# A change to a kernel

A Trainium2 kernel in raw Bass. Each change is traced through the code before it is run; then its result is given, and at the end why.

## The inputs

From the reference program:

~~~python
kernel_name = 'mk_adaln_attn_ffn_d2_seqx_r8_00ec2e'
~~~

The reference program's inputs, by name, type and shape:

~~~text
x: float32 [4, 256, 256]
fside_BxSxS_0: float32 [4, 256, 256]
cond_512: float32 [4, 64]
L0_cond_w: float32 [256]
L0_cond_u: float32 [256]
L0_attn_Wq: float32 [256, 256]
L0_attn_bq: float32 [256]
L0_attn_Wk: float32 [256, 256]
L0_attn_bk: float32 [256]
L0_attn_Wv: float32 [256, 256]
L0_attn_bv: float32 [256]
L0_attn_Wo: float32 [256, 256]
L0_attn_bo: float32 [256]
L0_cond2_w: float32 [256]
L0_cond2_u: float32 [256]
L0_ffn_W1: float32 [1024, 256]
L0_ffn_b1: float32 [1024]
L0_ffn_W2: float32 [256, 1024]
L0_ffn_b2: float32 [256]
L1_cond_w: float32 [256]
L1_cond_u: float32 [256]
L1_attn_Wq: float32 [256, 256]
L1_attn_Wk: float32 [256, 256]
L1_attn_Wv: float32 [256, 256]
L1_attn_Wb: float32 [256, 16]
L1_attn_bb: float32 [16]
L1_attn_Wo: float32 [256, 256]
L1_cond2_w: float32 [256]
L1_cond2_u: float32 [256]
L1_ffn_wg: float32 [256, 8]
L1_ffn_fc1_w: float32 [8, 256, 1024]
L1_ffn_fc1_b: float32 [8, 1024]
L1_ffn_fc2_w: float32 [8, 1024, 256]
L1_ffn_fc2_b: float32 [8, 256]
~~~

## The kernel

This version passes the check below. Parts that the changes do not touch are left out, as marked.

~~~python
from contextlib import ExitStack
import numpy as np
import concourse.bass as bass
from concourse import mybir
F32 = mybir.dt.float32
F32R = mybir.dt.float32r
BF16 = mybir.dt.bfloat16
I32 = mybir.dt.int32
ALU = mybir.AluOpType
ACT = mybir.ActivationFunctionType
AX = mybir.AxisListType
P = 128
B, T, D = 4, 256, 256
N = B * T
CT = D // P
H = 16
HD = D // H
HALF = HD // 2
QT = T // P
VW = HD + 1
NW = 2
NV = 3
GH = 4
NG = H // GH
NGS = (H // GH, 3 * H // GH)
HID = 1024
MT = HID // P
E = 8
CAP = 2 * N // E
TD = 64
NT = N // P
BLK = 32
NB = P // BLK
NS = T // BLK
HQ = 4
Q4 = H // HQ
QP = Q4 // 2
KG = 9
KP = 8
NK = 3
VB = Q4 * HD + Q4
RUNS_Q = ((0, 1), (0, 2), (1, 3), (0, 1))
RUNS_K = ((0, 2), (0, 2), (0, 1), (2, 3))
SROWS = sum(hi - lo for lo, hi in RUNS_Q) * HD
MROWS = SROWS + 2
MASKED = -1e30
NO_KEY = 1e20
TWO_BF16_ONES = float(np.array([0x3F803F80], np.uint32).view(np.float32)[0])
EXP30 = float(np.exp(np.float32(30.0)))
ROUND = 12582912.0
QMAX = 7.0
THRESHOLD = 0.05
SCORE_SCALE = 1.0 / HD ** 0.5
PRODUCTS = ((0, 0), (0, 1), (1, 0))
RINGS = {
    ("proj", 0): ("big", ("act", "dve")), ("proj", 1): ("mid", ("dve",)), ("vproj", None): ("mid", ("act", "dve")),
    ("scores", 0): ("big", ("dve",)), ("scores", 1): ("mid", ("dve",)),
    ("probs", 0): ("big", ("act",)), ("probs", 1): ("mid", ("act",)),
    ("kscores", None): ("mid", ("act",)), ("kdiag", None): ("mid", ("act",)), ("kprobs", None): ("mid", ("act",)),
    ("pv", 0): ("big", ("act",)), ("pv", 1): ("mid", ("act",)),
    ("otr", 0): ("big", ("dve",)), ("otr", 1): ("mid", ("dve",)),
    ("oT", 0): ("big", ("act",)), ("oT", 1): ("mid", ("act",)),
    ("wo", 0): ("big", ("dve",)), ("wo", 1): ("mid", ("dve",)),
    ("fc1", None): ("big", ("act",)), ("fc2", None): ("big", ("act",)),
    ("count", None): ("mid", ("act",)), ("ytok", None): ("mid", ("act",)), ("xtok", None): ("mid", ("act",)), ("dispT", None): ("small", ("dve",)),
    ("up", None): ("duo", ("dve",)), ("down", None): ("rest", ("dve",)),
    ("max", None): ("small", ("act",)), ("kmax", None): ("small", ("act",)),
    ("solve", None): ("small", ("dve",)),
    ("route", None): ("mid", ("dve",)), ("rank", None): ("small", ("dve",)),
    ("slots", None): ("small", ("dve",)), ("gates", None): ("small", ("dve",)),
}
BANKS = {"big": ((0, 1, 2), (3, 4, 5)), "mid": ((0,), (1,), (2,), (3,)), "small": ((6,), (7,)),
         "duo": ((0, 1), (3, 4)), "rest": ((2,), (5,))}
def ring_of(step):
    if (step[0], None) in RINGS:
        return RINGS[step[0], None]
    return RINGS.get((step[0], step[1] if len(step) > 1 else None))
def group_blocks(g):
    return (7,) if g < 2 else ((0, 6), (1, 5), (2, 4))[g // 2 - 1] if g < 8 else (3,)
def group_heads(g):
    return (0, Q4) if g == 8 else (g % 2 * QP, g % 2 * QP + QP)
def later_blocks(g):
    return ((0,), (1, 6), (2, 5), (3, 4))[g // 2]
def score_heads(j):
    t, r = divmod(j, 3)
    return (4 * t, 4 * t + 4) if r == 2 else (4 * t + 2 * r, 4 * t + 2 * r + 2)
def spread(chain, ahead):
    o = []
    for i, unit in enumerate(chain):
        o += [unit] + ahead[i * len(ahead) // len(chain):(i + 1) * len(ahead) // len(chain)]
    return o
def first_layer():
    units = [(0, 2), (1, 0), (0, 3), (1, 1), (2, 0), (2, 1), (1, 2), (3, 0), (2, 2), (1, 3), (3, 1), (2, 3), (3, 2), (3, 3)]
    stream = [("wkv", *units[0])]
    for i, unit in enumerate(units):
        stream += [("wkv", *units[i + 1])] if i + 1 < len(units) else []
        stream += [("back", *unit), ("weigh", *unit)]
    stream = iter(stream)
    order, vector = [], []
    def both(*steps):
        order.extend(steps)
        vector.extend(steps)
    def others(*steps):
        order.extend(steps)
    def vec(*steps):
        vector.extend(steps)
    def recur(n=1):
        for _ in range(n):
            step = next(stream)
            both(step)
            if step[0] == "wkv":
                both(("scale", *step[1:]))
    both(("keys", 0), ("values", 0), ("wkv", 0, 0), ("scale", 0, 0), ("keys", 1), ("back", 0, 0), ("weigh", 0, 0), ("gate", 0, 0))
    both(("values", 1), ("wkv", 0, 1), ("scale", 0, 1), ("back", 0, 1))
    others(("proj", 0, 0))
    vec(("proj", 0, 0))
    both(("largest", 0), ("split", 0, 0), ("weigh", 0, 1), ("gate", 0, 1), ("keys", 2), ("keys", 3), ("values", 2))
    recur(1)
    others(("proj", 0, 1))
    both(("values", 3), ("largest", 1))
    vec(("proj", 0, 1))
    both(("scores", 0, 0, 0), ("limit", 0), ("limit", 1))
    recur(1)
    both(("scores", 0, 0, 1), ("split", 0, 1), ("scores", 0, 0, 2))
    recur(1)
    both(("scores", 0, 0, 3), ("minus", 0, 0), ("max", 0, 0), ("ternary", 0))
    recur(1)
    for b in range(B):
        nxt, third, last = b + 1 < B, b + 2 < B, b - 1
        if third:
            both(("gate", 0, b + 2))
        both(("probs", 0, b, 0))
        if nxt:
            both(("scores", 0, b + 1, 0))
        if b:
            both(("oT", 0, last))
        recur()
        both(("probs", 0, b, 1))
        if nxt:
            both(("scores", 0, b + 1, 1))
        if third:
            others(("proj", 0, b + 2))
        if b:
            others(("wo", 0, last))
        recur()
        if third:
            vec(("proj", 0, b + 2))
        if b:
            vec(("wo", 0, last))
            both(("gate", 1, last))
        else:
            both(("ternary", 1))
        both(("probs", 0, b, 2))
        if nxt:
            both(("scores", 0, b + 1, 2))
        recur()
        both(("probs", 0, b, 3))
        if nxt:
            both(("scores", 0, b + 1, 3), ("minus", 0, b + 1))
        if b:
            others(("fc1", last, 0), ("fc1", last, 1))
        if nxt:
            others(("max", 0, b + 1))
        if third:
            both(("split", 0, b + 2))
        recur()
        recur()
        both(("pv", 0, b))
        if b == 0:
            both(("alpha", 0), ("alpha", 1))
        recur()
        if b:
            others(("fc2", last))
        others(("otr", 0, b))
        recur()
        if b:
            vec(("fc2", last))
        vec(("otr", 0, b))
        if b < B - 1:
            recur()
    last = B - 1
    both(("oT", 0, last))
    recur(2)
    both(("wo", 0, last), ("gate", 1, last))
    others(("fc1", last, 0), ("fc1", last, 1), ("fc2", last))
    for step in stream:
        both(step)
        if step[0] == "wkv":
            both(("scale", *step[1:]))
    vec(("fc2", last))
    both(("quant",))
    return order, vector
def make_order():
    def groups(kind, layer, b):
        n = {"kscores": KG, "kprobs": KP}.get(kind, NGS[layer])
        return [(kind, layer, b, j) for j in range(n)]
    o = first_layer()[0]
    def vproj(b):
        return [("vproj", b, 0), ("vproj", b, 1)]
    def pv(b):
        return [("pv", 1, b, 0), ("pv", 1, b, 1)]
    def otr(b):
        return [[("otr", 1, b, 0)], [("otr", 1, b, 1)]]
    def keys_then_queries(b):
        return [("proj", 1, b, 1), ("split", 1, b, 1), ("proj", 1, b, 0), ("split", 1, b, 0)]
    o += [("requant", 0), ("gate", 2, 0)] + keys_then_queries(0) + [("qload", 0)] + vproj(0) + [("requant", 1), ("gate", 2, 1)]
    o += keys_then_queries(1) + [("qload", 1)] + vproj(1) + [("requant", 2), ("requant", 3), ("gate", 2, 2)]
    o += groups("kscores", 1, 0) + [("kmax", 1, 0)] + groups("scores", 1, 0)[:6] + [("kdiag", 0, 0), ("kdiag", 0, 1), ("den", 0), ("blocks", 0)]
    o += groups("kprobs", 1, 0) + groups("scores", 1, 0)[6:] + [("minus", 1, 0), ("max", 1, 0)]
    o += groups("kscores", 1, 1) + [("kmax", 1, 1)] + keys_then_queries(2)
    o += [("kdiag", 1, 0), ("kdiag", 1, 1), ("den", 1), ("blocks", 1)] + groups("kprobs", 1, 1) + groups("probs", 1, 0) + [("qload", 2)] + vproj(2)
    def one_each(steps):
        return [[step] for step in steps]
    def queries(b):
        return one_each(groups("scores", 1, b)) + [[("minus", 1, b), ("max", 1, b)]]
    def out(b):
        return [[("oT", 1, b)], [("wo", 1, b), ("gate", 3, b)]]
    p1, p2, p3 = (one_each(groups("probs", 1, b)) for b in range(1, B))
    def inverted(b):
        return one_each(groups("kscores", 1, b)) + [[("kmax", 1, b)]], [[("kdiag", b, 0)], [("kdiag", b, 1), ("den", b), ("blocks", b)]]
    (k2, d2), (k3, d3) = inverted(2), inverted(3)
    ahead = [k2 + [[("gate", 2, 3)], [("proj", 1, 3, 1), ("split", 1, 3, 1)]] + d2 + [[("proj", 1, 3, 0), ("split", 1, 3, 0)]] + one_each(vproj(3))
             + queries(1),
             k3 + otr(0) + d3 + p1[:4] + [[("oT", 1, 0)]] + p1[4:8] + out(0)[1:] + p1[8:] + [[("qload", 3)]] + queries(2),
             otr(1) + p2[:4] + [[("oT", 1, 1)]] + p2[4:8] + out(1)[1:] + p2[8:]
             + queries(3),
             otr(2) + p3[:4] + [[("oT", 1, 2)]] + p3[4:8] + out(2)[1:] + p3[8:]]
    for b in range(B):
        solve = [[("inverse", b), ("solve", b, 0, 0), ("solve", b, 0, 1)]]
        for s in range(1, NS):
            solve += [[(kind, b, s - (kind == "update"), half) for half in range(2)] for kind in ("update", "solve")]
        o += sum(spread(solve, ahead[b]), [])
        if b + 2 < B:
            o += groups("kprobs", 1, b + 2)[:6]
        else:
            o += [("route", i) for i in range(B - 1) if b == B - 1] + [("count",)] * (b == B - 1)
        o += pv(b)
        if b + 2 < B:
            o += groups("kprobs", 1, b + 2)[6:]
    last = sum(out(B - 1), [])
    o += [("wfirst", 0, 0), ("otr", 1, B - 1, 0), ("otr", 1, B - 1, 1), ("wsplit", 0, 0), last[0], ("wfirst", 0, 1)] + last[1:]
    o += [("wfirst", 1, 0), ("wsplit", 0, 1), ("route", B - 1)] + [("ytok", i) for i in range(B)] + [("xtok", i) for i in range(B)]
    o += [("wfirst", 1, 1), ("choice", 0), ("choice", 1), ("rank", 0), ("rank", 1), ("onehot", 0), ("slots", 0), ("gather", 0)]
    o += [("wsplit", 1, 0), ("weights",), ("dispT", 0), ("gates", 0), ("up", 0, 0), ("onehot", 1), ("onehot", 2), ("slots", 1), ("gather", 1)]
    o += [("slots", 2), ("gather", 2), ("hsplit", 0, 0), ("up", 0, 1), ("wsplit", 1, 1), ("dispT", 1), ("onehot", 3), ("slots", 3)]
    for e in range(E - 2):
        o += [("hsplit", e, 1), ("wsplit", e + 2, 0), ("up", e + 1, 0), ("dispT", e + 2)]
        more = [("gather", e + 3)] if e + 3 < E else []
        o += more + [("hsplit", e + 1, 0), ("down", e, 0), ("down", e, 1)] + [("onehot", n) for n in range(e + 4, min(E, e + 5))]
        o += [("wsplit", e + 2, 1), ("up", e + 1, 1)] + [("slots", n) for n in range(e + 4, min(E, e + 5))]
    o += [("hsplit", E - 2, 1), ("up", E - 1, 0), ("hsplit", E - 1, 0), ("down", E - 2, 0), ("down", E - 2, 1), ("up", E - 1, 1),
          ("hsplit", E - 1, 1), ("down", E - 1, 0), ("down", E - 1, 1)]
    return o
ORDER = make_order()
def lag(order):
    o, held, solving = [], [], False
    for step in order:
        if step[0] == "den":
            o += held
            held = []
        chain = step[0] in ("inverse", "update", "solve", "den", "blocks")
        if step[0] == "inverse":
            solving = True
        if solving and not chain:
            if step[0:2] == ("gate", 2):
                o.append(step)
                continue
            if step[0] == "minus" or step[0] == "kscores" and step[3] == KG - 1:
                o += held + [step]
                held = []
                continue
# ... lines 272 to 279 left out
        if step[0] in ("update", "solve") and step[-1] == 1 or not solving:
# ... lines 281 to 283 left out
DVE_ORDER = lag(first_layer()[1] + ORDER[len(first_layer()[0]):])
assert all([s for s in DVE_ORDER if s[0] == k] == [s for s in ORDER if s[0] == k]
           for k in ("wkv", "weigh", "gate", "minus", "split"))
assert [s for s in DVE_ORDER if ring_of(s) and ring_of(s)[0] == "big" and "dve" in ring_of(s)[1]] == \
    [s for s in ORDER if ring_of(s) and ring_of(s)[0] == "big" and "dve" in ring_of(s)[1]]
def count_rings():
    seen = {r: 0 for r in BANKS}
    freed = {(r, s, e): 0 for r in BANKS for s in range(len(BANKS[r])) for e in ("act", "dve")}
    last = {}
    out = {}
    for step in ORDER:
# ... lines 295 to 298 left out
        n = seen[ring]
        slot = n % len(BANKS[ring])
        before = {}
        for bank in BANKS[ring][slot]:
            before.update(last.get(bank, {}))
        seen[ring] += 1
        after = {}
# ... lines 306 to 312 left out
USE = count_rings()
NUMBER = {}
for _step in ORDER:
    NUMBER[_step] = sum(1 for s in NUMBER if s[0] == _step[0])
CONSTS = {"ident": P, "tri": P, "ones": P, "cos": T, "sin": CT * T, "masks": 4 * P, "rev": E,
          "trash": 2 * NT}
CONST_W = sum(CONSTS.values())
CONST_AT = {}
# ... lines 321 to 324 left out
COLS = {"w": 4 * CT, "u": 4 * CT, "bq": CT, "bk": CT, "bo": CT, "b1": MT, "b2": CT, "fb1": E * MT}
COL_W = sum(COLS.values())
COL_AT = {}
# ... lines 328 to 331 left out
PARTS_W = 2 * 2 * (CT * HID + MT * D + MT * CAP + CT * CAP)
def program(nc, d):
    with ExitStack() as ctx:
        def sem(name):
            return ctx.enter_context(nc.semaphore(name))
        words = (nc.sbuf_usable_end - nc.sbuf_base) // 4 - 16
        with nc.sbuf_tensor("arena", [P, words], F32) as arena:
            pass
        ctx.enter_context(nc.sbuf_tensor("below_parts", [P, words - PARTS_W], F32))
        psum = ctx.enter_context(nc.psum_tensor("psum", [P, 8, 512], F32))
        top = [0]
        def take(n, at=None):
            if at is None:
                at, top[0] = top[0], top[0] + n
                assert top[0] <= words, (top[0], words)
            return arena[:, at:at + n]
        def v3(ap, a):
            return ap.rearrange("p (a b) -> p a b", a=a)
# ... lines 350 to 356 left out
        QK, KQ, QK_STRICT, KQ_STRICT = range(4)
# ... lines 358 to 365 left out
        G = [v3(take(CT * N), CT) for _ in range(2)]
# ... lines 367 to 387 left out
        otok = v3(take(QT * D), QT)
        oT = v3(take(CT * T), CT)
        mnegs = {k: take(QT * H) for k in ("max", "kmax")}
        mparts = {k: take(QT * H).bitcast(BF16) for k in ("max", "kmax")}
        mT = [take(P // 2).bitcast(BF16) for _ in range(2)]
        rec = take(QT * H)
# ... lines 394 to 419 left out
        def oraw(layer, b):
            return v3(oraw0 if layer == 0 else invT[b % 2], 4)
# ... lines 422 to 436 left out
        def parts_of(name, rows, n):
            return [[ctx.enter_context(nc.sbuf_tensor(f"{name}_{which}_parts{i}", [P, rows, n], F32R))
                     for which in ("first", "second")] for i in range(2)]
# ... lines 440 to 442 left out
        w_parts = [fc1_parts, parts_of("fc2", MT, D)]
        rows_order = [s for s in ORDER if s[0] in ("max", "kmax")]
        tern_flat = take(CT * HID, at=r1 + 4 * (H * T // 2))
        oraw0 = take(QT * H * 32, at=r1 + 5 * (H * T // 2))
# ... lines 447 to 449 left out
        def tern_tmp(i):
            return v3(tern_flat, (CT, MT)[i])
        def tern_junk(i):
            return v3(prob_flat[:, i * CT * HID:(i + 1) * CT * HID], (CT, MT)[i])
        def tern_part(i, k):
            return small[:, 8 + 3 * i + k:9 + 3 * i + k]
        def limit(i, k):
            return small[:, 24 + 2 * i + k:25 + 2 * i + k]
        def x_count(g, b):
            return (g - 1) * B + b + 1
        def stack_of(name, layer, b):
            return b % (NK if layer and name == "k" else 2)
        def stack_count(name, layer, b):
            loads = [(l, i) for l in range(layer + 1) for i in range(B) if (l, i) <= (layer, b) and (l or name != "kq")
                     and stack_of(name, l, i) == stack_of(name, layer, b)]
            return 16 * len(RUNS_Q) * len(loads)
        def row_count(name, layer, b):
            n = b // 2 + 1
            if layer and name == "q":
                n += B // 2
            return 16 * n * (1 if name == "q" else HQ)
        R = {}
        rt_at = [0]
        def ra(n):
            rt_at[0] += n
            return rt[:, rt_at[0] - n:rt_at[0]]
# ... lines 476 to 489 left out
        def big(slot, bank):
            return psum[:, 3 * slot + bank, :]
        def wide(slot):
            return psum[:, 3 * slot:3 * slot + 2, :]
        def bank_of(slot):
            return psum[:, slot, :]
        def one(layer, slot):
            return bank_of(slot) if layer else wide(slot)[:, 0, :]
        def heads_of(layer, slot, j):
            if layer:
                first, last = score_heads(j)
                n = last - first
                return [(n == QP, first, last, bank_of(slot).rearrange("p (h t) -> p h t", h=n))]
            return [(True, j * GH, (j + 1) * GH, wide(slot).rearrange("p a (h t) -> p (a h) t", h=2)),
                    (False, j * GH, (j + 1) * GH, big(slot, 2).rearrange("p (h t) -> p h t", h=GH))]
        def block_cols(slot, heads, most, n):
            at = 0 if n == most else heads * most
            return bank_of(slot)[:, at:at + heads * n].rearrange("p (q n) -> p q n", q=heads)
        def score_cols(slot, g, s):
            first, last = group_heads(g)
            return block_cols(slot, last - first, (group_blocks(g)[-1] + 1) * BLK, (s + 1) * BLK)
        def later_cols(slot, g, s):
            return block_cols(slot, QP, T - (later_blocks(g)[0] + 1) * BLK, T - (s + 1) * BLK)
        def acc(half):
            return psum[:, 4 + half, :].rearrange("p (q i) -> p q i", q=QP)
        def single(slot):
            return psum[:, 6 + slot, :]
# ... lines 517 to 522 left out
        ones_ready = sem("ones_rows_ready")
# ... lines 524 to 536 left out
        parts_ready = [sem(f"{n}_parts_ready") for n in ("q", "k")]
# ... lines 538 to 574 left out
        HALVES = [slice(i * H // 2, (i + 1) * H // 2) for i in range(2)]
        def bt(b):
            return slice(b * T, (b + 1) * T)
        def wait_done(eng, step, by):
            ring, slot, n, before, after = USE[step]
            eng.wait_ge(freed[ring, slot, by], after[by])
        def wait_pe(eng, step):
            eng.wait_ge(written[USE[step][0]], USE[step][2] + 1)
        Z_PER_B = 2 * (NS - 1)
        def z_count(b, s, half):
            return Z_PER_B * b + 2 * (s - 1) + half + 1
        def upd_count(b, s, half):
            return Z_PER_B * b + 2 * s + half + 1
        @block.sync
        def _(sp):
# ... lines 590 to 603 left out
            def load_half(e, i):
                if e >= NW:
                    sp.wait_ge(w_second[i], e - NW + 1)
                sp.dma_start(fcw[e % NW][i], d[("fc1", "fc2")[i]][e]).then_inc(w_loaded[e % NW], 16)
            def load_expert(e):
                for i in range(2):
                    load_half(e, i)
            def load_stack(name, layer, b, i, runs):
                at = stack_of(name, layer, b)
                rows = d["parts"][layer * B + b, i].rearrange("a c (e h) t -> (a c e) h t", h=H)
                r = 0
                for lo, hi in runs:
                    sp.dma_start(stack[name, at][r:r + (hi - lo) * HD, :, :], rows[lo * HD:hi * HD, :, :]
                                 ).then_inc(stacked[name, at], 16)
                    r += (hi - lo) * HD
            for step in ORDER:
                kind = step[0]
                if kind == "split":
                    layer, b = step[1:3]
                    n = layer * B + b
                    of = step[3:] or (1, 0)
                    for o in of:
                        sp.wait_ge(parts_ready[o], n + 1)
                        sp.dma_start(d["parts"][n, 1 - o].rearrange("a c p t -> p a c t"),
                                     part[:, o].rearrange("p a (c t) -> p a c t", c=CT)).then_inc(parts_stored[o], 16)
                    if 1 in of:
                        sp.wait_ge(parts_stored[1], 16 * (n + 1))
                        if layer == 0 and b >= 2:
                            wait_pe(sp, ("probs", 0, b - 2, NGS[0] - 1))
                        elif layer == 1:
                            wait_pe(sp, ("probs", 0, b + 2, NGS[0] - 1) if b < 2 else ("probs", 1, max(0, b - NK), NGS[1] - 1)
                                    if b >= NK else ("fc2", B - 1))
                        load_stack("k", layer, b, 0, RUNS_K)
                        if layer:
# ... lines 638 to 641 left out
                            elif b >= 2:
                                wait_pe(sp, ("kprobs", 1, b - 2, KP - 1))
                            load_stack("kq", layer, b, 0, RUNS_Q)
                    if layer == 0:
                        sp.wait_ge(parts_stored[0], 16 * (n + 1))
                        load_stack("q", layer, b, 1, RUNS_Q)
                elif kind == "qload":
                    b = step[1]
                    sp.wait_ge(parts_stored[0], 16 * (B + b + 1))
                    wait_pe(sp, ("probs", 0, b + 2, NGS[0] - 1) if b < 2 else ("probs", 1, b - 2, NGS[1] - 1))
                    load_stack("q", 1, b, 1, RUNS_Q)
                elif kind in ("max", "kmax"):
                    _, layer, b = step
                    name = "q" if kind == "max" else "kq"
# ... lines 656 to 678 left out
                elif kind == "pv" and step[1] == 1 and step[2] and step[3] == 0:
                    b = step[2]
                    wait_pe(sp, ("probs", 1, b, NGS[1] - 1))
                    if b == B - 1:
                        sp.wait_ge(w_loaded[0], 16)
                    for e, i in (((1, 1),), ((0, 0),), ((0, 1), (1, 0)))[b - 1]:
                        load_half(e, i)
                    if b == B - 1:
                        wait_pe(sp, ("vproj", B - 1, 1))
                        sp.dma_start(b2b, d["fb2"].rearrange("(o e) c -> o e c", o=1).to_broadcast([P, E, D])).then_inc(b2_loaded, 16)
                elif kind in ("ytok", "xtok"):
# ... lines 690 to 701 left out
        def _(pe):
            def acquire(step):
                ring, slot, n, before, after = USE[step]
                for key in before:
                    pe.wait_ge(freed[key], before[key])
                return slot
            def mm(out, lhsT, rhs, start=True, stop=True):
                return nc.tensor.matmul(out, lhsT, rhs, start=start, stop=stop)
            def wrote(step, ins):
                ins.then_inc(written[USE[step][0]], 1)
            count = {}
            for step in ORDER:
                kind = step[0]
                i = count.get(kind, 0)
                count[kind] = i + 1
                if kind == "proj":
                    layer, b = step[1:3]
                    g = 0 if layer == 0 else 2
                    pe.wait_ge(gated, NUMBER["gate", g, b] + 1)
                    if b == 0:
                        pe.wait_ge(loaded[f"att{layer}"], 16 * (5 if layer == 0 else 3))
# ... lines 723 to 731 left out
                        for t in range(QT):
                            for ci in range(CT):
                                tok = b * T + t * P
                                last = mm(big(slot, 2)[:, t * D:(t + 1) * D], y[:, ci, tok:tok + P], wv[:, ci, :],
                                          ci == 0, ci == CT - 1)
                    wrote(step, last)
                elif kind == "vproj":
                    _, b, a = step
                    if b == 0:
                        pe.wait_ge(loaded["wv1"], 32)
                    slot = acquire(step)
                    for s in range(a * NB, (a + 1) * NB):
                        for ci in range(CT):
                            tok = b * T + s * BLK
                            for hh in range(HQ):
                                out = bank_of(slot)[hh * BLK:(hh + 1) * BLK, (s % NB) * VB:(s % NB + 1) * VB]
                                last = mm(out, G[0][:, ci, tok:tok + BLK], wvb[:, ci, hh, :], ci == 0, ci == CT - 1)
                    wrote(step, last)
                elif kind == "kscores":
                    _, layer, b, g = step
                    if g == 0:
                        pe.wait_ge(stacked["kq", b % 2], stack_count("kq", layer, b))
                        pe.wait_ge(stacked["k", stack_of("k", layer, b)], stack_count("k", layer, b))
                    slot = acquire(step)
                    q_, k_ = stack["kq", b % 2], stack["k", stack_of("k", layer, b)]
                    mask = maskb[:, QK_STRICT, :]
                    blocks = group_blocks(g)
                    first, end = group_heads(g)
                    for s in blocks:
                        n = (s + 1) * BLK
                        for q in range(first, end):
                            for hh in range(HQ):
                                h = hh * Q4 + q
                                mm(score_cols(slot, g, s)[hh * BLK:(hh + 1) * BLK, q - first, :], q_[0:SROWS, h, s * BLK:(s + 1) * BLK],
                                   k_[0:SROWS, h, 0:n], s == blocks[0] and q == first, False)
                    for s in blocks:
                        n = (s + 1) * BLK
                        for hh in range(HQ):
                            rows = slice(hh * BLK, (hh + 1) * BLK)
                            last = mm(score_cols(slot, g, s)[rows, :, n - BLK:n], identb[:, rows],
                                      mask[:, rows].unsqueeze(1).to_broadcast([P, end - first, BLK]), False, s == blocks[-1])
                    wrote(step, last)
                elif kind == "kdiag":
                    _, b, a = step
                    pe.wait_ge(mrows["kq", b % 2], row_count("kq", 1, b))
                    if b == 0:
                        pe.wait_ge(ones_ready, NK)
                    slot = acquire(step)
                    q_, k_ = stack["kq", b % 2], stack["k", stack_of("k", 1, b)]
                    mask = maskb[:, KQ_STRICT, :]
                    for m in range(BLK // 2):
                        s, q = divmod(a * BLK // 2 + m, Q4)
                        for hh in range(HQ):
                            h = hh * Q4 + q
                            cols_ = slice(s * BLK, (s + 1) * BLK)
                            mm(bank_of(slot)[hh * BLK:(hh + 1) * BLK, m * BLK:(m + 1) * BLK], k_[0:MROWS, h, cols_],
                               q_[0:MROWS, h, cols_], m == 0, False)
                    for hh in range(HQ):
                        rows = slice(hh * BLK, (hh + 1) * BLK)
                        last = mm(bank_of(slot)[rows, :].rearrange("p (m i) -> p m i", i=BLK), identb[:, rows],
                                  mask[:, rows].unsqueeze(1).to_broadcast([P, BLK // 2, BLK]), False, True)
                    wrote(step, last)
                elif kind == "kprobs":
                    _, layer, b, g = step
                    slot = acquire(step)
                    q_, k_ = stack["kq", b % 2], stack["k", stack_of("k", layer, b)]
                    for s in later_blocks(g):
                        cols_ = later_cols(slot, g, s)
                        for q in range(g % 2 * QP, g % 2 * QP + QP):
                            for hh in range(HQ):
                                h = hh * Q4 + q
                                last = mm(cols_[hh * BLK:(hh + 1) * BLK, q % QP, :],
                                          k_[0:MROWS, h, s * BLK:(s + 1) * BLK], q_[0:MROWS, h, (s + 1) * BLK:T])
                    wrote(step, last)
                elif kind == "scores":
                    _, layer, b, j = step
                    par = b % 2
                    if j == 0:
                        pe.wait_ge(stacked["q", par], stack_count("q", layer, b))
                        pe.wait_ge(stacked["k", stack_of("k", layer, b)], stack_count("k", layer, b))
                        if i == 0:
                            pe.wait_ge(casts_ready, 4)
                    slot = acquire(step)
                    q_, k_ = stack["q", par], stack["k", stack_of("k", layer, b)]
                    mask = maskb[:, QK, :]
                    for late, first, end, out in heads_of(layer, slot, j):
                        rows, n = (slice(P, T), T) if late else (slice(0, P), P)
                        for h in range(first, end):
                            mm(out[:, h - first, :], q_[0:SROWS, h, rows], k_[0:SROWS, h, 0:n], layer == 0 or h == first, False)
                            if layer == 0:
                                last = mm(out[:, h - first, n - P:n], identb, mask, False, True)
                        if layer:
                            last = mm(out[:, :, n - P:n], identb, mask.unsqueeze(1).to_broadcast([P, end - first, P]), False, True)
                    wrote(step, last)
                elif kind in ("max", "kmax"):
                    n = rows_order.index(step)
                    pe.wait_ge(mparts_ready[kind], NUMBER[step] + 1)
                    slot = acquire(step)
                    out = single(slot)[:, 0:P // 2].bitcast(BF16)
                    wrote(step, nc.tensor.transpose(out[0:2 * QT * H, :], mparts[kind], identb))
                elif kind == "probs":
                    _, layer, b, j = step
                    par = b % 2
                    if j == 0:
                        pe.wait_ge(mrows["q", par], row_count("q", layer, b))
                        if b == 0:
                            pe.wait_ge(ones_ready, NK if layer else 2)
                    slot = acquire(step)
                    q_, k_ = stack["q", par], stack["k", stack_of("k", layer, b)]
# ... lines 841 to 850 left out
                elif kind == "pv":
                    layer, b = step[1:3]
                    wait_done(pe, ("probs", layer, b, NGS[layer] - 1), "act")
                    if layer == 0:
                        wait_done(pe, ("proj", 0, b), "dve")
                        val = vflat[b % NV]
                    else:
# ... lines 858 to 866 left out
                    wrote(step, last)
                elif kind == "otr":
                    layer, b = step[1:3]
                    wait_done(pe, ("pv", layer, b, 1) if layer else ("pv", 0, b), "act")
# ... lines 871 to 877 left out
                    wrote(step, last)
                elif kind == "oT":
                    _, layer, b = step
                    wait_done(pe, ("otr", 1, b, 1) if layer else ("otr", 0, b), "dve")
                    slot = acquire(step)
                    out = v3(one(layer, slot), CT)
# ... lines 884 to 888 left out
                elif kind == "wo":
                    _, layer, b = step
                    wait_done(pe, ("oT", layer, b), "act")
                    slot = acquire(step)
                    out = v3(one(layer, slot), CT)
                    for co in range(CT):
                        for ci in range(CT):
                            last = mm(out[:, co, :], wo[:, ci, co * P:(co + 1) * P], oT[:, ci, :],
                                      ci == 0, ci == CT - 1)
                    wrote(step, last)
                elif kind == "fc1":
                    _, b, half = step
                    if i == 0:
                        pe.wait_ge(tern_ready, 2)
                    pe.wait_ge(gated, NUMBER["gate", 1, b] + 1)
                    slot = acquire(step)
                    out = wide(slot).rearrange("p a (m t) -> p (a m) t", m=2)
# ... lines 906 to 920 left out
                elif kind == "update":
                    _, b, s, half = step
                    wait_done(pe, ("solve", b, s, half), "dve")
                    if s == 0:
                        wait_done(pe, ("kprobs", 1, b, KP - 1), "act")
                        if b == 0:
                            pe.wait_ge(pad_ready, 1)
# ... lines 928 to 935 left out
                elif kind == "solve":
                    _, b, s, half = step
                    if s == 0:
                        pe.wait_ge(invT_ready, b + 1)
                        wait_done(pe, ("vproj", b, 1), "act")
                    else:
                        pe.wait_ge(z_ready, z_count(b, s, half))
# ... lines 943 to 951 left out
                elif kind == "route":
                    b = step[1]
                    pe.wait_ge(gated, NUMBER["gate", 3, b] + 1)
                    pe.wait_ge(loaded["att1"], 16 * 4)
                    slot = acquire(step)
# ... lines 957 to 979 left out
                    def earlier(out, rows):
                        mm(out, trib, rows, True, False)
                        for t in range(NT - 1):
                            last = mm(out[:, t + 1:], onesb, rows[:, t:t + 1].to_broadcast([P, NT - 1 - t, E]), False, t == NT - 2)
                        return last
# ... lines 985 to 1049 left out
        def _(act):
            own = [0]
            def step_(ins):
                own[0] += 1
                ins.then_inc(act_own, 1)
            def settle():
                act.wait_ge(act_own, own[0])
            def filled(step):
                wait_pe(act, step)
                return USE[step][1]
            def give_back(step, ins):
                ins.then_inc(freed[USE[step][0], USE[step][1], "act"], 1)
            A = nc.scalar.activation
# ... lines 1063 to 1066 left out
            for step in ORDER:
# ... lines 1068 to 1109 left out
                elif kind == "proj" and step[1] == 0:
# ... lines 1111 to 1113 left out
                    if n:
                        for o in range(2):
                            act.wait_ge(parts_ready[o], n)
                            act.wait_ge(parts_stored[o], 16 * n)
                    for o, bias in ((0, col["bq"]), (1, col["bk"])):
# ... lines 1119 to 1187 left out
                elif kind == "pv":
                    layer, b = step[1:3]
                    slot = filled(step)
                    if layer == 0:
                        if b:
                            wait_pe(act, ("otr", 0, b - 1))
                    else:
                        wait_pe(act, ("solve", b, NS - 1, 1))
# ... lines 1196 to 1236 left out
                elif kind == "fc2":
                    b = step[1]
                    slot = filled(step)
                    if b:
                        wait_pe(act, ("pv", 0, b) if b < B - 1 else ("oT", 0, b))
                    for c in range(CT):
                        ins = A(ffn[b][:, c, :], big(slot, 0)[:, c * T:(c + 1) * T], ACT.Identity,
# ... lines 1244 to 1292 left out
        def _(dve):
            V = nc.vector
            own = [0]
            def st(ins):
                own[0] += 1
                ins.then_inc(dve_own, 1)
            def settle():
                dve.wait_ge(dve_own, own[0])
            def link(ins):
                st(ins)
                settle()
            def filled(step):
                wait_pe(dve, step)
                return USE[step][1]
            def give_back(step, ins):
                ins.then_inc(freed[USE[step][0], USE[step][1], "dve"], 1)
            def after_give_back(step):
                wait_done(dve, step, "dve")
            def r3(name, s=None):
                return v3(R[name] if s is None else R[name][s], NT)
            def e8(ap):
                return ap.unsqueeze(2).to_broadcast([P, NT, E])
# ... lines 1315 to 1330 left out
            for step in DVE_ORDER:
# ... lines 1332 to 1363 left out
                elif kind == "weigh":
# ... lines 1365 to 1377 left out
                    if c == 2:
                        wait_pe(dve, ("proj", 0, b))
                    elif c == 3:
                        wait_pe(dve, ("fc1", b, 1))
# ... lines 1382 to 1411 left out
                elif kind == "split":
# ... lines 1413 to 1419 left out
                    else:
                        of, o = (1, 0), slice(0, 2)
                        wait_done(dve, ("proj", layer, b), "act")
                    link(V.tensor_tensor(qf[:, o], qf[:, o], part[:, o, 0], ALU.subtract))
                    link(V.tensor_copy(part[:, o, 1], qf[:, o]))
                    for i in of:
                        V.tensor_tensor(part[:, i, 2], qf[:, i], part[:, i, 1], ALU.subtract).then_inc(parts_ready[i], 1)
                    for i in of:
                        dve.wait_ge(parts_ready[i], n + 1)
                elif kind == "kscores":
                    _, layer, b, g = step
# ... lines 1431 to 1440 left out
                    if g == 0 and b:
                        wait_pe(dve, ("kmax", 1, b - 1))
                        wait_done(dve, ("kscores", layer, b - 1, KG - 1), "act")
                    link(V.tensor_scalar_min(hi, mneg[:, ss, qs], NO_KEY))
                    link(V.scalar_tensor_tensor(out=lo, in0=mneg[:, ss, qs], scalar=NO_KEY, in1=hi, op0=ALU.min,
                                                op1=ALU.subtract))
                    V.tensor_tensor(nbias.rearrange("p (s q) -> p s q", q=Q4)[:, ss, qs], hi, lo, ALU.add).then_inc(nbias_ready, 1)
                    if g == KG - 1:
                        dve.wait_ge(nbias_ready, NUMBER[step] + 1)
                        V.nop().then_inc(mparts_ready["kmax"], 1)
                elif kind == "scores":
                    _, layer, b, j = step
# ... lines 1453 to 1569 left out
                elif kind == "den":
                    b = step[1]
                    wait_done(dve, ("kscores", 1, b, KG - 1), "act")
                    link(V.tensor_scalar_max(ncc[b], ncc[b], 1e-20))
                    link(V.reciprocal(ncc[b], ncc[b]))
                    link(V.scalar_tensor_tensor(out=ncc[b], in0=ncc[b], scalar=-1.0, in1=beta[b % 2], op0=ALU.mult,
                                                op1=ALU.mult))
                elif kind == "blocks":
                    b = step[1]
                    if b >= 2:
                        dve.wait_ge(inv_ready, b - 1)
                    wait_done(dve, ("kdiag", b, 1), "act")
                    st(V.transpose(cTs[b % 2], ncc[b]))
                    st(V.transpose(blkAs[b % 2].rearrange("p (i j) -> p i j", i=BLK), diag.rearrange("p (n i) -> p i n", i=BLK)))
                    settle()
                    V.nop().then_inc(blocks_ready, 1)
                elif kind == "inverse":
                    b = step[1]
                    dve.wait_ge(inv_ready, b + 1)
                    if b >= 2:
                        wait_pe(dve, ("otr", 1, b - 2, 1))
                    V.transpose(invT[b % 2].rearrange("p (n i) -> p i n", i=BLK),
                                blkX.rearrange("p (i j) -> p i j", i=BLK)).then_inc(invT_ready, 1)
# ... lines 1593 to 1687 left out
                elif kind == "weights":
# ... lines 1689 to 1691 left out
                    for i in range(2):
                        st(V.tensor_tensor(R["gate"][i], R["m"][i], R["rec"], ALU.mult))
                    settle()
                    st(V.tensor_tensor(r3("t1"), r3("oh", 0), e8(R["gate"][0]), ALU.mult))
                    link(V.tensor_tensor(r3("free"), r3("oh", 1), e8(R["gate"][1]), ALU.mult))
                    link(V.tensor_tensor(R["t1"], R["t1"], R["free"], ALU.add))
                    share, half = (R[k].rearrange("p (n s) -> p n s", s=2) for k in ("share", "half"))
# ... lines 1699 to 1743 left out
                elif kind == "down":
                    _, e, s = step
                    slot = filled(step)
                    dve.wait_ge(bias_ready, 2 * e + s + 1)
                    row = eo[e % 2][:, s, :]
                    settle()
                    ins = V.scalar_tensor_tensor(out=row, in0=big(slot, 2)[:, 0:D], scalar=slot_gate[:, 2 * e + s:2 * e + s + 1],
                                                 in1=row, op0=ALU.mult, op1=ALU.add)
                    give_back(step, ins)
        @block.gpsimd
        def _(pool):
            own = [0]
            def link(ins):
                own[0] += 1
                ins.then_inc(pool_own, 1)
                pool.wait_ge(pool_own, own[0])
            RED = bass.bass_isa.ReduceOp
            G_ = nc.gpsimd
            def ones_rows(par):
                two = stack["k", par][SROWS:MROWS, :, :].rearrange("p h t -> p (h t)").bitcast(F32)
                G_.memset(two, TWO_BF16_ONES).then_inc(ones_ready, 1)
                pool.wait_ge(ones_ready, par + 1)
            ones_rows(0)
            ones_rows(1)
            for flat in vflat + [uflat]:
                G_.memset(flat, 1.0).then_inc(aug_ready, 1)
            for step in ORDER:
                kind = step[0]
                if kind == "largest":
                    i = step[1]
                    pool.wait_ge(tern_in, i + 1)
                    G_.partition_all_reduce(small[:, 34 + i:35 + i], small[:, 32 + i:33 + i], P, RED.max
                                            ).then_inc(tern_max, 1)
                    pool.wait_ge(tern_max, i + 1)
                elif kind == "ternary":
                    i = step[1]
                    pool.wait_ge(tern_above, 2 * (i + 1))
                    pool.wait_ge(tern_abs, i + 1)
                    G_.partition_all_reduce(small[:, 16 + 3 * i:19 + 3 * i], small[:, 8 + 3 * i:11 + 3 * i], P, RED.add
                                            ).then_inc(tern_sum, 1)
                    pool.wait_ge(tern_sum, i + 1)
                elif kind == "quant":
                    pool.wait_ge(amax_in, 1)
                    G_.partition_all_reduce(small[:, 65:66], small[:, 64:65], P, RED.max).then_inc(amax_out, 1)
                    pool.wait_ge(amax_out, 1)
                elif kind == "qload" and step[1] == 0:
                    pool.wait_ge(parts_ready[0], B + 1)
                    wait_done(pool, ("fc2", B - 1), "act")
                    pool.wait_ge(gate_ready, NUMBER["weigh", 3, B - 1] + 1)
                    ones_rows(2)
                    G_.memset(ublk, 0.0).then_inc(pad_ready, 1)
                elif kind == "wo" and step[1] == 0 and step[2] == B - 1:
                    wait_pe(pool, step)
                    for w_, n_ in ((wq, "wq1"), (wk, "wk1"), (wo, "wo1")):
                        G_.dma_start(w_, d[n_]).then_inc(loaded["att1"], 16)
                elif kind == "blocks":
                    b = step[1]
                    if b == B - 1:
                        wait_pe(pool, ("vproj", B - 1, 1))
                        G_.dma_start(wgate, d["wg"]).then_inc(loaded["att1"], 16)
                    pool.wait_ge(blocks_ready, b + 1)
                    if b:
                        pool.wait_ge(invT_ready, b)
                    A3 = blkAs[b % 2].rearrange("p (i j) -> p i j", i=BLK)
                    X3 = blkX.rearrange("p (i j) -> p i j", i=BLK)
                    link(G_.tensor_tensor(A3, A3, cTs[b % 2].unsqueeze(2).to_broadcast([P, BLK, BLK]), ALU.mult))
                    link(G_.memset(blkX, 0.0))
                    link(G_.affine_select(out=X3, in_=X3, compare_op=ALU.not_equal, fill=1.0, base=0,
                                          pattern=[[1, BLK], [-1, BLK]], channel_multiplier=0))
                    for k in range(BLK - 1):
                        rows, w = BLK - 1 - k, k + 1
                        tmp = blkT[:, 0:rows * w].rearrange("p (i j) -> p i j", i=rows)
                        link(G_.tensor_tensor(tmp, A3[:, k + 1:BLK, k:k + 1].to_broadcast([P, rows, w]),
                                              X3[:, k:k + 1, 0:w].to_broadcast([P, rows, w]), ALU.mult))
                        ins = G_.tensor_tensor(X3[:, k + 1:BLK, 0:w], X3[:, k + 1:BLK, 0:w], tmp, ALU.add)
                        if k < BLK - 2:
                            link(ins)
                        else:
                            ins.then_inc(inv_ready, 1)
                            pool.wait_ge(inv_ready, b + 1)
                elif kind == "gather":
                    e = step[1]
                    if e == 0:
                        pool.wait_ge(ytok_stored, 16 * B)
                    if e >= 2:
                        wait_pe(pool, ("dispT", e - 2))
                    pool.wait_ge(ids_ready, e + 1)
                    for s in range(2):
                        G_.indirect_dma_start(out=dtok[e % 2][:, s, :], out_offset=None, in_=d["disp"][0:N, :],
                                              in_offset=bass.IndirectOffsetOnAxis(ap=ids[:, 2 * e + s:2 * e + s + 1], axis=0)
                                              ).then_inc(dtok_loaded[e % 2], 16)
                elif kind == "down":
                    _, e, s = step
                    if e == 0 and s == 0:
                        pool.wait_ge(xtok_stored, 16 * B)
                    if e and s == 0:
                        pool.wait_ge(scattered, 16 * 2 * e)
                    wait_done(pool, step, "dve")
                    G_.indirect_dma_start(out=d["out"], out_offset=bass.IndirectOffsetOnAxis(
                        ap=ids[:, 2 * e + s:2 * e + s + 1], axis=0), in_=eo[e % 2][:, s, :], in_offset=None, compute_op=ALU.add
                    ).then_inc(scattered, 16)
def _tables():
# ... lines 1846 to 1857 left out
    out["rev"] = np.tile(E - np.arange(E), (P, 1))
    out["trash"] = E * CAP + np.arange(2 * NT)[None, :] * P + p[:, None]
    return np.concatenate([np.asarray(out[k], np.float32) for k in CONSTS], axis=1)
def _rows(a):
    return np.ascontiguousarray(a.reshape(-1, P, a.shape[-1]).transpose(1, 0, 2))
def _col(a):
    return a.reshape(-1, P).T
def kernel(**inputs):
# ... lines 1866 to 1886 left out
    for name, arr in arrays.items():
        arrays[name] = np.ascontiguousarray(arr)
        d[name] = nc.dram_tensor(name, arr.shape, mybir.dt.from_np(arr.dtype), kind="ExternalInput").ap()
    d["parts"] = nc.dram_tensor("parts", (2 * B, 2, 3, CT, P, T), BF16, kind="Internal").ap()
    d["disp"] = nc.dram_tensor("dispatched", (E * CAP + 2 * N, D), F32, kind="Internal").ap()
    d["eo"] = nc.dram_tensor("expert_rows", (E * CAP, D), F32, kind="Internal").ap()
    d["out"] = nc.dram_tensor("out", (N, D), F32, kind="ExternalOutput").ap()
# ... lines 1894 to 1897 left out
~~~

## The check

Each version is built for the chip and then run in the instruction-level simulator with its race detector on. The run must end, and the outputs must be finite and agree with the reference within bounds. A version can fail by a data race, a semaphore race, a deadlock, NaN or inf, wrong values, a read of memory that it has not written, or a refusal by the build. The simulator fills memory that was never written with NaN and refuses most reads of bytes that still belong to an earlier tile. The race detector takes semaphore waits and drains, with what follows from them, as order. Queue order serves between TensorE's matmuls and transposes, except in the row-tile case below; on another engine it does not order a compute instruction's write after an earlier compute instruction's read, whatever the distance. It also counts as data races, when nothing orders them, two engines on one PSUM bank and 32-partition quadrant, reads included; two matmuls from different row tiles of one tiling mode into one bank and quadrant; and two Pool instructions in which different Q7 cores both read or both write the same 16 partitions, the cores being counted from each operand's start partition. A wait on an engine's compute instruction covers its earlier compute instructions. Most reads of SBUF or PSUM bytes last written under another tensor's name are refused, padding included.

## Change 1, to the kernel above

~~~diff
--- before.py
+++ after.py
@@ -201,14 +201,16 @@
         return [("pv", 1, b, 0), ("pv", 1, b, 1)]
     def otr(b):
         return [[("otr", 1, b, 0)], [("otr", 1, b, 1)]]
-    def keys_then_queries(b):
-        return [("proj", 1, b, 1), ("split", 1, b, 1), ("proj", 1, b, 0), ("split", 1, b, 0)]
-    o += [("requant", 0), ("gate", 2, 0)] + keys_then_queries(0) + [("qload", 0)] + vproj(0) + [("requant", 1), ("gate", 2, 1)]
-    o += keys_then_queries(1) + [("qload", 1)] + vproj(1) + [("requant", 2), ("requant", 3), ("gate", 2, 2)]
-    o += groups("kscores", 1, 0) + [("kmax", 1, 0)] + groups("scores", 1, 0)[:6] + [("kdiag", 0, 0), ("kdiag", 0, 1), ("den", 0), ("blocks", 0)]
-    o += groups("kprobs", 1, 0) + groups("scores", 1, 0)[6:] + [("minus", 1, 0), ("max", 1, 0)]
-    o += groups("kscores", 1, 1) + [("kmax", 1, 1)] + keys_then_queries(2)
-    o += [("kdiag", 1, 0), ("kdiag", 1, 1), ("den", 1), ("blocks", 1)] + groups("kprobs", 1, 1) + groups("probs", 1, 0) + [("qload", 2)] + vproj(2)
+    def keys(b):
+        return [("proj", 1, b, 1), ("split", 1, b, 1)]
+    def queries_of(b):
+        return [("proj", 1, b, 0), ("split", 1, b, 0)]
+    o += [("requant", 0), ("gate", 2, 0)] + keys(0) + vproj(0) + [("requant", 1), ("requant", 2), ("requant", 3), ("gate", 2, 1)]
+    o += groups("kscores", 1, 0) + [("kmax", 1, 0)] + keys(1) + [("kdiag", 0, 0), ("kdiag", 0, 1), ("den", 0), ("blocks", 0)]
+    o += queries_of(0) + [("qload", 0)] + groups("kprobs", 1, 0) + queries_of(1) + [("qload", 1)] + vproj(1)
+    o += groups("kscores", 1, 1) + [("kmax", 1, 1), ("gate", 2, 2)] + groups("scores", 1, 0)[:6]
+    o += [("kdiag", 1, 0), ("kdiag", 1, 1), ("den", 1), ("blocks", 1)] + groups("scores", 1, 0)[6:] + [("minus", 1, 0), ("max", 1, 0)]
+    o += keys(2) + groups("kprobs", 1, 1)
     def one_each(steps):
         return [[step] for step in steps]
     def queries(b):
@@ -219,11 +221,12 @@
     def inverted(b):
         return one_each(groups("kscores", 1, b)) + [[("kmax", 1, b)]], [[("kdiag", b, 0)], [("kdiag", b, 1), ("den", b), ("blocks", b)]]
     (k2, d2), (k3, d3) = inverted(2), inverted(3)
-    ahead = [k2 + [[("gate", 2, 3)], [("proj", 1, 3, 1), ("split", 1, 3, 1)]] + d2 + [[("proj", 1, 3, 0), ("split", 1, 3, 0)]] + one_each(vproj(3))
-             + queries(1),
+    p0 = one_each(groups("probs", 1, 0))
+    mixed = [unit for pair in zip(k2, p0) for unit in pair] + p0[len(k2):]
+    ahead = [mixed + one_each(vproj(2)) + [[("gate", 2, 3)], keys(3)] + d2 + [queries_of(2), [("qload", 2)], queries_of(3)]
+             + one_each(vproj(3)) + queries(1),
              k3 + otr(0) + d3 + p1[:4] + [[("oT", 1, 0)]] + p1[4:8] + out(0)[1:] + p1[8:] + [[("qload", 3)]] + queries(2),
-             otr(1) + p2[:4] + [[("oT", 1, 1)]] + p2[4:8] + out(1)[1:] + p2[8:]
-             + queries(3),
+             otr(1) + p2[:4] + [[("oT", 1, 1)]] + p2[4:8] + out(1)[1:] + p2[8:] + queries(3),
              otr(2) + p3[:4] + [[("oT", 1, 2)]] + p3[4:8] + out(2)[1:] + p3[8:]]
     for b in range(B):
         solve = [[("inverse", b), ("solve", b, 0, 0), ("solve", b, 0, 1)]]
@@ -774,8 +777,8 @@
                 elif kind == "kdiag":
                     _, b, a = step
                     pe.wait_ge(mrows["kq", b % 2], row_count("kq", 1, b))
-                    if b == 0:
-                        pe.wait_ge(ones_ready, NK)
+                    if b in (0, NK - 1):
+                        pe.wait_ge(ones_ready, b + 1)
                     slot = acquire(step)
                     q_, k_ = stack["kq", b % 2], stack["k", stack_of("k", 1, b)]
                     mask = maskb[:, KQ_STRICT, :]
@@ -1786,8 +1789,8 @@
                     pool.wait_ge(amax_in, 1)
                     G_.partition_all_reduce(small[:, 65:66], small[:, 64:65], P, RED.max).then_inc(amax_out, 1)
                     pool.wait_ge(amax_out, 1)
-                elif kind == "qload" and step[1] == 0:
-                    pool.wait_ge(parts_ready[0], B + 1)
+                elif step == ("split", 1, 0, 1):
+                    pool.wait_ge(parts_ready[1], B + 1)
                     wait_done(pool, ("fc2", B - 1), "act")
                     pool.wait_ge(gate_ready, NUMBER["weigh", 3, B - 1] + 1)
                     ones_rows(2)
~~~

### Trace

1. Hunks, in order.
 - make_order, first hunk: `keys_then_queries` becomes `keys` and `queries_of`. Layer 1's steps up to the first solve are reordered: `requant` 1 to 3 earlier, query projections later, `probs` (1,0), `vproj(2)` and the queries of batch 2 no longer before the solve. It touches the mid ring (banks 0-3), `stack`, `part`, `mT`, `beta`, `parts_ready`, `parts_stored`.
 - second hunk: `ahead[0]` gets `mixed` (kscores of batch 2 alternating with probs of batch 0), `vproj(2)`, keys of 3, `d2`, queries of 2 and 3. `ahead[2]` is only reflowed.
 - PE `kdiag`: the wait on `ones_ready` goes from 3 at b=0 to 1 at b=0 and 3 at b=2.
 - Pool: `ones_rows(2)` and the `ublk` memset move to step ("split",1,0,1), with a wait on `parts_ready[1]` instead of `parts_ready[0]`.

2. Are step counts kept? For batch 0 the list has keys, vproj, kscores (9), kmax, kdiag, queries, qload, kprobs (8), scores 6+6, minus/max, and 12 probs in `p0`. Batch 1 has keys, queries, qload, vproj, kscores, kdiag, kprobs, with scores in `queries(1)`. Batch 2 has keys early, then kscores, vproj, d2, queries and qload in `ahead[0]`, and kprobs after solve 0. Batch 3 has keys, queries and vproj in `ahead[0]`, qload in `ahead[1]`. `zip(k2, p0)` pairs 10 with 12, and `p0[10:]` supplies the last two. Nothing is lost or doubled.

3. Per-kind numbering. Key splits run 0,1,2,3 and query splits 0,1,2,3, so `sp.wait_ge(parts_ready[o], n + 1)` with n = 4..7 still counts each o in sequence. `gate` 2 keeps 0,1,2,3. `rows_order` becomes kmax0, kmax1, max0, ..., and it is built from ORDER, so PE's index follows; how the left-out ACT and SP lines recycle `mT` is not visible.

4. SP key loads. Batch 0 and 1 wait for ("probs",0,2) and (0,3), both layer 0. Batch 2 goes to k slot 2 after `fc2`. Batch 3 returns to slot 0 and waits for `("probs", 1, 0, 11)`. Could SP stop for ever there? `p0` ends at unit 21 of `ahead[0]` and keys(3) is unit 25, so PE reaches those probs first. They need `row_count("q",1,0)`, which SP supplies at max(1,0), before the solve. The kq load of batch 2 waits for ("kprobs",1,0,7), which precedes keys(2); batch 3 waits for (1,1,7), also earlier. These close.

5. Query loads. qload 0 and 1 wait on layer 0 probs; qload 2 (unit 29) waits on ("probs",1,0,11), before it; qload 3 in `ahead[1]` follows `p1`. Each is preceded by its own query split: 0 and 1 directly, 2 at unit 28, 3 at unit 30.

6. `ones_ready`. kdiag 0 reads k slot 0 rows 80-81: count 1 is slot 0's memset. kdiag 1 has no wait, yet slot 1 needs count 2. PE passed `pe.wait_ge(ones_ready, NK if layer else 2)` at ("probs",0,0,0) in layer 0, so count 2 is already observed. kprobs 0 and 1 use the same slots. Slot 2 is first read over 82 rows at kdiag 2, which waits 3; probs (1,0,0) earlier in PE order waits 3 too. The SP load of slot 2 writes rows 0-79 only, disjoint from the memset.

7. Pool move. At ("split",1,0,1) Pool waits for `parts_ready[1]` of 5, `fc2` by ACT, and the last `weigh`. parts_ready[1] reaches 5 after DVE's key split of batch 0. Formerly the fifth `parts_ready[0]` followed that same key split. What differs is only DVE's query projection and split of batch 0; whether any retired buffer lies under slot 2 or `ublk` with a reader in that gap depends on left-out allocation lines. The reduction inputs to the wait chain, requant 0 and gate (2,0), precede either point. Nothing Pool needs is behind it, so no stall.

8. Mid ring against the delayed DVE. `spread` has 15 chain units; `ahead[0]` now has 22+2+1+1+2+3+2+13 = 46 units. Cuts fall at 3,6,9,...,42,46. So three units follow each chain unit, and the last trip has scores 42-44 plus minus/max. Does PE overrun four mid slots while DVE holds its work until a later solve half? `ahead[1]` has 10+2+2+4+1+4+1+4+1+13 = 42 units, with runs of three scores per trip at its end (cuts 30,33,36,39,42), the same density for DVE-freed slots. In units 0-8 kscores alternate with ACT-freed probs, no denser than three kscores per trip. Units 30-32 hold one projection and two vproj, again three. `minus` and kscores 8 flush the held list, and `den` does too. The exact delay is in left-out lines of `lag`, but no larger burst appears.

9. DVE order assertions. gate 2 steps overtake held ones when solving; the only one there is gate (2,3), and no gate 3 is held in `ahead[0]`. Splits and minus remain in sequence among the held steps. The assertions hold on what is printed.

10. `beta`. den reads `beta[b % 2]` after `wait_done(dve, ("kscores", 1, b, KG - 1), "act")`. vproj's `VB = Q4 * HD + Q4` carries four extra columns, presumably beta's source. Formerly vproj(b) preceded kscores of b for every b, so an ACT write of beta would be covered by that wait. Now vproj(2) is units 22-23, after kscores of 2. Does den(2) still have an order? vproj is freed by both `("act", "dve")` from one bank, so the two engines must be ordered there, and DVE's vproj(2) runs before den(2), since `den` flushes the held list. If DVE waits on ACT in that step, ACT's write is covered; if DVE itself writes beta, its own completion wait decides. If ACT goes second and writes beta, den(2) may race. The vproj bodies are left out, so this stays open.

11. Overwriting beta: vproj(2) writes slot 0 after den(0) in order, and vproj(3) at 31-32 writes slot 1 after den(1); den(2), unit 27, precedes vproj(3), and they use different slots. Order of the steps is preserved; the waits are unseen.

12. PE reads of `G[0]` by vproj: vproj(1) comes after the proj of batch 1, which waited for gate (2,1); vproj(2) after keys(2) with gate (2,2); vproj(3) after keys(3). These close by `pe.wait_ge(gated, ...)`.

13. Update of batch 0 waits for ("kprobs",1,0,7) by ACT and `pad_ready`; both come earlier. pv 0 follows solve 0 and waits for `("probs", 1, 0, 11)`, now inside `ahead[0]`, still before it.

14. Weighing: the printed lines close the stack, ones-row, load and deadlock questions. The riskiest access is den(2)'s read of `beta[0]`, with the ordering of vproj's two bank readers as the probable closer. No certain fault follows, so the forecast is a pass, with a data race at den(2) as the main alternative.

Verdict before the run: it passes the check (chance of passing: 60 in 100).

### Result

The version passed the check. It also gave the right result on a Trainium2 chip.

## Why change 1 passed

A near version deadlocked:

~~~text
DeadlockException: Deadlock detected!
simulate(): machine quiescent with 9 timeline(s) still parked — deadlock:
  Core 0: PL waits for DVE, DVE waits for ACT, ACT waits for PE, PE waits for PL.
  Core 0: PL is stuck at I-10280 (TensorTensor, kernel.py:1812): blocks_ready (Sem188) is 0 and must be >= 1. DVE I-8805 (EventSemaphore, just before kernel.py:1410) would add 1, but comes 2 instructions after I-8802, where DVE is stuck; 3 more instructions would add to it.
[cut]
~~~

From that version to this one:

~~~diff
--- before.py
+++ after.py
@@ -224,5 +224,5 @@
     p0 = one_each(groups("probs", 1, 0))
     mixed = [unit for pair in zip(k2, p0) for unit in pair] + p0[len(k2):]
-    ahead = [mixed + [[("gate", 2, 3)], keys(3)] + d2 + [queries_of(2), [("qload", 2)]] + one_each(vproj(2)) + [queries_of(3)]
+    ahead = [mixed + one_each(vproj(2)) + [[("gate", 2, 3)], keys(3)] + d2 + [queries_of(2), [("qload", 2)], queries_of(3)]
              + one_each(vproj(3)) + queries(1),
              k3 + otr(0) + d3 + p1[:4] + [[("oT", 1, 0)]] + p1[4:8] + out(0)[1:] + p1[8:] + [[("qload", 3)]] + queries(2),
@@ -778,6 +778,6 @@
                     _, b, a = step
                     pe.wait_ge(mrows["kq", b % 2], row_count("kq", 1, b))
-                    if b == 0:
-                        pe.wait_ge(ones_ready, NK)
+                    if b in (0, NK - 1):
+                        pe.wait_ge(ones_ready, b + 1)
                     slot = acquire(step)
                     q_, k_ = stack["kq", b % 2], stack["k", stack_of("k", 1, b)]
@@ -1790,6 +1790,6 @@
                     G_.partition_all_reduce(small[:, 65:66], small[:, 64:65], P, RED.max).then_inc(amax_out, 1)
                     pool.wait_ge(amax_out, 1)
-                elif kind == "qload" and step[1] == 0:
-                    pool.wait_ge(parts_ready[0], B + 1)
+                elif step == ("split", 1, 0, 1):
+                    pool.wait_ge(parts_ready[1], B + 1)
                     wait_done(pool, ("fc2", B - 1), "act")
                     pool.wait_ge(gate_ready, NUMBER["weigh", 3, B - 1] + 1)
~~~

The riskiest place is the order of Pool's third `ones_rows` against its own step ("blocks", 0).

The near version kept `pe.wait_ge(ones_ready, NK)`, a count of 3, at kdiag of batch 0, and issued `ones_rows(2)` at ("qload", 0). The new order puts that qload after ("blocks", 0). Pool therefore stopped at I-10280 with `blocks_ready` 0. DVE raises it only after `wait_done(dve, ("kdiag", b, 1), "act")`, ACT needs PE's kdiag, and PE needs the third `ones_ready`, still ahead of Pool. This is the printed loop PL, DVE, ACT, PE, PL. The cut message does not name PE's semaphore; `ones_ready` is likely.

The kernel before the change had the same two lines safely, because ("qload", 0) preceded ("blocks", 0) in its ORDER.

Two edits break the loop. kdiag 0 now waits only `b + 1`, 1, met by the opening `ones_rows(0)`. `ones_rows(2)` now comes at ("split", 1, 0, 1), before ("blocks", 0) in Pool's stream, and its waits need only the batch 0 key split, `fc2` and the last `weigh`. Either edit alone appears enough to break this loop; not run. Slot 2's rows remain covered: probs (1,0,0) and kdiag of batch 2 wait for 3.

The rule comes from the code: an engine passes its steps in order, so an increment behind a blocked wait never fires.

The trace in hindsight. Steps 6 and 7 decided it: kdiag 0 needs only count 1, and the moved Pool block waits on nothing behind it. They did not test the loop through `blocks_ready` that the near version met.

Step 3 is false in "`rows_order` becomes kmax0, kmax1, max0": the list starts with the four layer 0 `max` steps, and that sequence is only the start of layer 1's part.

Step 6 has the rows wrong. `RUNS_Q` sums to 6 and `HD` is 16, so `SROWS` is 96 and `MROWS` 98: the ones rows are 96-97, kdiag reads 98 rows, and the SP load writes rows 0-95. Its argument that the load and the memset are disjoint stands.

The other counts hold: 15 chain units, 46 and 42 ahead units.

The pass settles, for the simulator, step 10's doubt over `beta`, step 8's over mid slots and step 7's over reused memory. Steps 3, 7, 8, 10 and 11 rested partly on left-out lines.

To carry over. When steps are reordered in a kernel whose engines all walk one step list, check for each semaphore that its increment does not come, in the incrementing engine's stream, after a wait that depends on the waiting step. Here that was `ones_ready` against `blocks_ready`.
